# A change to a kernel

A Trainium2 kernel in raw Bass. Each change is traced through the code before it is run; then its result is given, and at the end why.

## The inputs

The reference program's inputs, by name, type and shape:

~~~text
L0_attn_x: float32 [4, 1024, 256]
L0_attn_w_attn: float32 [768, 256]
L0_attn_w_proj: float32 [256, 256]
L0_ffn_gate_w: float32 [8, 256]
L0_ffn_gate_b: float32 [8]
L0_ffn_expert_bias: float32 [8]
L0_ffn_w1: float32 [8, 256, 1024]
L0_ffn_b1: float32 [8, 1024]
L0_ffn_w2: float32 [8, 1024, 256]
L0_ffn_b2: float32 [8, 256]
~~~

## The kernel

This version passes the check below. Parts that the changes do not touch are left out, as marked.

~~~python
from contextlib import ExitStack
import concourse.bass as bass
from concourse import mybir
F32 = mybir.dt.float32
F16 = mybir.dt.float16
BF16 = mybir.dt.bfloat16
I32 = mybir.dt.int32
ALU = mybir.AluOpType
ACT = mybir.ActivationFunctionType
X_AX = mybir.AxisListType.X
B, T, D = 4, 1024, 256
NT = B * T
NC = NT // 128
CPB = T // 128
H = 16
E = 8
# ... lines 17 to 24 left out
C_ID, C_MASK, C_ME, C_MH, C_ONE, C_WT, C_SL, C_T, C_N = (0, 128, 256, 258, 266, 274, 282, 321, 322)
# ... lines 26 to 28 left out
        self.sem, self.n = sem, 0
    def up(self):
        self.n += 1
        return self.sem
def on(c):
    return 0 <= c < NC
# ... lines 35 to 38 left out
def program(nc, x, wall, wp, gb, eb, w1, b1, w2, b2, cst, cst2, tri, out):
    ctx = ExitStack()
    with ctx:
        def sb(name, shape, dt):
            return ctx.enter_context(nc.sbuf_tensor(name, shape, dt))
        def sem(name):
            return ctx.enter_context(nc.semaphore(name))
        PS = [ctx.enter_context(nc.psum_tensor(f"ps{i}", [128, 512], F32)) for i in range(8)]
        W = sb("W", [128, E * 8192], F16)
        ST = sb("ST", [128, 4096], F32)
        CT = sb("CT", [128, C_N], F32)
        XR = [sb(f"XR{i}", [128, 512], F32) for i in range(R)]
        xT = [sb(f"xT{i}", [128, 512], F16) for i in range(2)]
        WA = sb("WA", [128, 2, 2, 776], F16)
        AR = sb("AR", [128, 8960], F32)
        L = sb("L", [128, NC, E], F32)
        GBE = sb("GBE", [128, 2, E], F32)
        st6 = sb("st6", [128, 6], F32)
        mv = sb("mv", [128, 4, 2], F32)
        rsn = sb("rsn", [128, 2, 4, 2], F32)
        nv = sb("nv", [128, 4], F32)
        nr = sb("nr", [128, 2], F32)
        DN = sb("DN", [128, 16], F32)
        tri16 = sb("tri16", [128, 128], BF16)
        one16 = sb("one16", [128, 128], BF16)
        id16 = sb("id16", [128, 128], F16)
        B1 = sb("B1", [128, E, 8], F32)
# ... lines 66 to 72 stand in the diff
        EB = sb("EB", [128, E], F32)
        EH = sb("EH", [128, E], I32)
        SC = sb("SC", [128, E, 2], I32)
# ... lines 76 to 83 stand in the diff
        def cc(a, n, p=128):
            return CT[0:p, a:a + n]
# ... lines 86 to 93 stand in the diff
        Y32 = ar(6144, 256)
        YT2 = ar(6400, 256)
        XN = ar(6656, 256)
        V32 = [ar(6912 + 512 * i, 512).rearrange("p (h e) -> p h e", h=16) for i in range(2)]
        T32 = ar(7936, 512).rearrange("p (g h e) -> p g h e", g=2, h=8)
        WPF = ar(8448, 512).rearrange("p (k n) -> p k n", k=2)
        X16 = [t[:, 0:256].bitcast(F16) for t in XR]
# ... lines 101 to 113 stand in the diff
        R1 = VA[:, 0:256].rearrange("p (c e) -> p c e", e=E)
        R2 = VA[:, 256:512].rearrange("p (c e) -> p c e", e=E)
        O32 = VA[:, 512:768].rearrange("p (c e) -> p c e", e=E)
        TT = VA[:, 768:1032].rearrange("p (e c) -> p e c", e=E)
        PI = VA[:, 1032:1296].rearrange("p (e c) -> p e c", e=E)
        M1 = VA[:, 1296:1328]
        M2 = VA[:, 1328:1360]
        SLI = VA[:, 1360:1392].bitcast(I32)
        PLI = VA[:, 1392:1424].bitcast(I32)
        POSI = VA[:, 1424:1456].bitcast(I32)
        NSI = VA[:, 1456:1464].bitcast(I32)
# ... lines 125 to 130 left out
        EQS = VA[:, 0:624].bitcast(F16).rearrange("p (c s) -> p c s", c=32)
# ... lines 132 to 135 left out
        AO = [t[:, :].bitcast(F16).rearrange("p (c n) -> p c n", c=8) for t in XR[0:4]]
        wt = cc(C_WT, 8)
        NG = 4
        XG = [ar(i * 512, 512) for i in range(NG)]
        B2 = ar(2048, 2048)
        OUT = [ar(4096 + i * 256, 256) for i in range(3)]
        RB = [ar(4864 + i * 256, 256) for i in range(3)]
        es, es8, ids = (ar(6656 + i * NS, NS, I32) for i in range(3))
        XT16 = [ar(6144 + i * 256, 256, F16) for i in range(2)]
        H32 = [ST[:, i * 512:(i + 1) * 512] for i in range(2)]
        HH = [ST[:, 2048 + i * 256:2304 + i * 256].bitcast(F16) for i in range(4)]
        HL2 = [ST[:, 3072 + i * 256:3328 + i * 256].bitcast(F16) for i in range(4)]
        PT = PS[6][:, 0:256].bitcast(F16)
# ... lines 149 to 160 left out
        def weights(n):
            ex, i, q = n // 8, n % 8 // 4, n % 4
            src = staged(n, 1)
            if i == 0:
                o = ex * 8192 + q * 512
                return src, W[:, o:o + 512], W[:, o + 2048:o + 2560]
            o = ex * 8192 + 4096 + q * 1024
# ... lines 168 to 178 left out
            sem(n) for n in ("d_wall", "d_wp", "d_cst", "d_tri", "d_small", "d_cst2", "d_b2"))
        d_wm = [sem(f"d_wm{i}") for i in range(4)]
        d_ws = [sem(f"d_ws{i}") for i in range(4)]
        d_gat = [sem(f"d_gat{i}") for i in range(NG)]
        d_sca = [sem(f"d_sca{i}") for i in range(3)]
# ... lines 184 to 194 stand in the diff
            sem(n) for n in ("v_o16", "t_cnt", "v_es", "v_bo", "v_ao", "t_ids", "v_ids", "p_xg0"))
        v_rb, t_tx, a_tx, v_out, t_g2 = (sem(f"f_{n}") for n in ("rb", "ptx", "tx", "out", "g2"))
        t_g1, v_h, a_hh, v_hl, t_hd = (sem(f"f_{n}") for n in ("g1", "h", "hh", "hl", "hd"))
        dv, po = Count(sem("dv")), Count(sem("po"))
        def sync(e):
# ... lines 200 to 228 left out
            for p in range(NC + 5):
                c = p - 5
                if on(c):
                    e.wait_ge(S["res"], c + 1)
# ... lines 233 to 239 left out
                if on(c) and c + R < NC:
                    load_x(c + R)
                if p == NC:
                    e.wait_ge(v_wmx, NW)
                    e.dma_start(LC, cst2).then_inc(d_cst2, 16)
            e.dma_start(B2, b2).then_inc(d_b2, 16)
# ... lines 246 to 252 stand in the diff
            def xt(c):
                e.wait_ge(S["xl"], c + 1)
# ... lines 255 to 263 stand in the diff
            def x_part(c, l, k):
                return xT[c % 2][:, l * 256 + k * 128:l * 256 + (k + 1) * 128]
            def qk(c):
                e.wait_ge(S["xTc"], c + 1)
                if c == 0:
                    e.wait_ge(v_wa, 1)
                if c >= 1:
                    e.wait_ge(S["kt"], c)
# ... lines 272 to 275 left out
                            n += 1
                            a = e.matmul(PS[0][:, j * 128:(j + 1) * 128], WA[:, wl, k, j * 128:(j + 1) * 128],
                                         x_part(c, xl_, k), start=(n == 1), stop=(n == 6))
                a.then_inc(S["qk"], 1)
            def vg(c):
# ... lines 281 to 286 stand in the diff
                        n += 1
                        a = e.matmul(PS[1][:, 0:264], x_part(c, xl_, k), WA[:, wl, k, 512:776],
                                     start=(n == 1), stop=(n == 6))
                a.then_inc(S["vg"], 1)
            def ktr(c):
                e.wait_ge(S["phi"], c + 1)
# ... lines 293 to 317 stand in the diff
                e.wait_ge(S["t32"], n_state(c - 1))
                for g in range(2):
                    for i in range(2):
                        j = 2 * g + i
                        a = e.matmul(PS[5][:, j * 128:(j + 1) * 128], T32[:, g, 4 * i:4 * i + 4, :],
                                     QK[c % 2][:, g * 128:(g + 1) * 128], start=False, stop=True,
                                     skip_group_check=True)
                a.then_inc(S["in"], 1)
            def pv(c, i):
                e.wait_ge(s_[2 * i], c + 1)
                e.wait_ge(s_[2 * i + 1], c + 1)
                if i == 0:
                    e.wait_ge(S["vh"], c + 1)
                    if c >= 1:
                        e.wait_ge(S["y1"], c)
                for g in range(2):
                    for t in range(2):
                        for o in range(2):
                            j, b = 2 * g + i, 2 * t + o
                            a = e.matmul(PS[5][32 * b:32 * b + 32, j * 128:(j + 1) * 128],
                                         V32[c % 2][:, 8 * g + 4 * i + b, :],
                                         S32[2 * i + t][:, (2 * g + o) * 128:(2 * g + o + 1) * 128],
                                         start=(j == 0), stop=True, skip_group_check=True)
                a.then_inc(pv_[i], 1)
            def st(c):
                if c % CPB == CPB - 1:
                    return
                e.wait_ge(S["kt"], c + 1)
                e.wait_ge(S["vh"], c + 1)
                if n_state(c) > 1:
                    e.wait_ge(S["t32"], n_state(c) - 1)
                for g in range(2):
                    a = e.matmul(PS[6][:, g * 136:(g + 1) * 136], KT32[c % 2][:, g * 128:(g + 1) * 128],
                                 V32[c % 2][:, 8 * g:8 * g + 8, 0:17], start=(c % CPB == 0 and g == 0),
                                 stop=True, skip_group_check=True)
                a.then_inc(S["st"], 1)
            def yt1(c):
# ... lines 355 to 360 stand in the diff
                    a = e.transpose(PS[2][:, j * 128:(j + 1) * 128], YT1[:, j * 128:(j + 1) * 128], ID32)
                a.then_inc(S["yt1"], 1)
            def yt2(c):
                e.wait_ge(S["y"], c + 1)
                for k in range(2):
                    a = e.transpose(PS[2][:, k * 128:(k + 1) * 128], Y32[:, k * 128:(k + 1) * 128], ID32)
                a.then_inc(S["yt2"], 1)
            def pr(c):
                e.wait_ge(S["y2"], c + 1)
                if c == 0:
                    e.wait_ge(d_wp, 16)
                for k in range(2):
                    a = e.matmul(PS[2][:, 256:512], YT2[:, k * 128:(k + 1) * 128], WPF[:, k, :],
                                 start=(k == 0), stop=(k == 1))
                a.then_inc(S["pr"], 1)
            def counts():
                e.wait_ge(S["kt"], NC)
                e.wait_ge(p_tri, 1)
                e.wait_ge(v_o16, 2)
                e.matmul(PS[0][:, 0:256], tri16[:, :], O16, start=True, stop=True)
                e.wait_ge(p_one16, 1)
                e.matmul(PS[0][:, 256:512], one16[:, :], O16, start=True, stop=True).then_inc(t_cnt, 1)
            def mx(p):
                if p % 4 or not 1 <= p // 4 <= E:
# ... lines 385 to 425 stand in the diff
                    counts()
# ... lines 427 to 435 stand in the diff
                    e.wait_ge(v_ao, c // 8 + 1)
                a = e.matmul(PS[1][:, 0:NS], AO[c // 8][:, c % 8, :], BO[:, c, :], start=(c == 0), stop=(c == NC - 1))
            a.then_inc(t_ids, 1)
            def tx(s):
                e.wait_ge(d_gat[s % NG], 16 * (s // NG + 1))
                if s >= 1:
                    e.wait_ge(a_tx, s)
                x16 = XG[s % NG][:, 0:256].bitcast(F16)
                for i in range(4):
                    a = e.transpose(PT[:, i * 128:(i + 1) * 128], x16[:, i * 128:(i + 1) * 128], id16[:, :])
                a.then_inc(t_tx, 1)
# ... lines 447 to 450 left out
            def g1(s, f):
# ... lines 452 to 458 left out
                for k in range(2):
                    for wl, xl in ((0, 0), (0, 1), (1, 0)):
                        n += 1
                        off = wl * 2048 + k * 1024 + f * 128
                        a = e.matmul(dst, W[:, off:off + 57472][:, bass.ds(at[s], 128)],
                                     XT16[s % 2][:, xl * 256 + k * 128:xl * 256 + (k + 1) * 128],
# ... lines 465 to 467 left out
            def g2(s, f):
                h, fs = 2 * s + f // 4, slice(f % 4 * 128, f % 4 * 128 + 128)
# ... lines 470 to 473 left out
                off = 4096 + f * 512
                for src, w in ((HH, 512), (HL2, 256)):
                    a = e.matmul(PS[4 + s % 2][:, 0:w], src[h % 4][:, fs], W[:, off:off + 57344 + w][:, bass.ds(at[s], w)],
                                 start=(f == 0 and w == 512), stop=(f == 7), skip_group_check=True)
                if f == 3:
# ... lines 479 to 487 stand in the diff
                    g1(s, f)
                    if f == 2 and s + 1 < NS:
                        tx(s + 1)
                    if f == 4 and s + 1 < NS:
                        expert(s + 1)
                if t >= LAG:
                    g2((t - LAG) // 8, (t - LAG) % 8)
        def vector(e):
            e.wait_ge(d_wall, 16)
            e.tensor_tensor(SQ, WF, WF, ALU.mult).then_inc(v_sq, 1)
            def na(c):
# ... lines 499 to 506 left out
                if c >= 4:
                    e.wait_ge(S["nn"], c // 2 - 1)
                e.tensor_scalar(r_[:, 1], mv[:, c % 4 - 1:c % 4 + 1, 1], 1e-5, None, ALU.add).then_inc(dv.up(), 1)
                e.wait_ge(dv.sem, dv.n)
                e.tensor_scalar(r_[:, 2].bitcast(I32), r_[:, 1].bitcast(I32), 1, None,
                                ALU.logical_shift_right).then_inc(dv.up(), 1)
                e.wait_ge(dv.sem, dv.n)
                e.tensor_scalar(r_[:, 0].bitcast(I32), r_[:, 2].bitcast(I32), -1.0, float(0x5f3759df),
                                ALU.mult, ALU.add).then_inc(S["na"], 1)
            def nb(c):
                e.wait_ge(S["nn"], c // 2 + 1)
                if c >= 1:
                    e.wait_ge(S["xl"], c)
                e.tensor_scalar(XN, XR[c % R][:, 256:512], mv[:, c % 4, 0:1],
                                rsn[:, c // 2 % 2, 0, c % 2:c % 2 + 1],
                                ALU.subtract, ALU.mult).then_inc(S["nb"], 1)
# ... lines 523 to 530 stand in the diff
            e.tensor_scalar(ni[:, 0:1], nv[:, 2:3].bitcast(I32), 23, None, ALU.logical_shift_right).then_inc(dv.up(), 1)
            e.wait_ge(dv.sem, dv.n)
            e.tensor_scalar(ni[:, 0:1], ni[:, 0:1], 20, 240, ALU.max, ALU.min).then_inc(dv.up(), 1)
            e.wait_ge(dv.sem, dv.n)
            e.tensor_scalar(ni[:, 0:1], ni[:, 0:1], 1.0, None, ALU.add).then_inc(dv.up(), 1)
# ... lines 536 to 547 stand in the diff
            e.wait_ge(a_wa, 1)
            e.scalar_tensor_tensor(WA[:, 1, :, :], WF, sv(0), WA[:, 0, :, :], ALU.mult, ALU.subtract).then_inc(v_wa, 1)
            e.wait_ge(d_small, 48)
            e.tensor_reduce(BM[:, :], B1[:, :, :], X_AX, ALU.max, apply_absolute_value=True).then_inc(v_bm, 1)
            def largest_b1():
                e.wait_ge(t_bmx, 1)
                e.tensor_reduce(BMD[:, 8:9], PBX, X_AX, ALU.max).then_inc(dv.up(), 1)
                e.wait_ge(dv.sem, dv.n)
                e.tensor_scalar(BMD[:, 0:8], cc(C_ID, 8, 8), BMD[:, 8:9], None, ALU.mult).then_inc(v_bmd, 1)
            def exponent_b1():
                e.wait_ge(t_bma, 1)
                e.tensor_scalar(EB[:, :], PBA, 2.0 ** -47, 2.0 ** 113, ALU.max, ALU.min).then_inc(v_eb1, 1)
                e.wait_ge(v_eb1, 1)
                e.tensor_scalar(EB[:, :].bitcast(I32), EB[:, :].bitcast(I32), EXP, None,
                                ALU.bitwise_and).then_inc(dv.up(), 1)
                e.wait_ge(dv.sem, dv.n)
                e.tensor_scalar(EB[:, :].bitcast(I32), EB[:, :].bitcast(I32), float(1 << 23), None,
                                ALU.add).then_inc(dv.up(), 1)
                e.wait_ge(dv.sem, dv.n)
# ... lines 567 to 585 stand in the diff
                e.wait_ge(S["st"], n_state(c))
                if n_inter(c) > 0:
                    e.wait_ge(S["in"], n_inter(c))
                e.tensor_tensor(T32[:, :, :, 0:17], PS[6][:, 0:272].rearrange("p (g h e) -> p g h e", g=2, h=8),
                                mh, ALU.mult).then_inc(S["t32"], 1)
            def y(c):
# ... lines 592 to 594 left out
                e.tensor_scalar(d, o[:, :, 16:17], 1e-6, None, ALU.add).then_inc(dv.up(), 1)
# ... lines 596 to 600 left out
                e.tensor_tensor(Y32.rearrange("p (h e) -> p h e", h=16), o[:, :, 0:16],
                                d.broadcast_to((128, 16, 16)), ALU.mult).then_inc(S["y"], 1)
            def res(c):
                xb = XR[c % R]
                e.wait_ge(S["pr"], c + 1)
                e.tensor_tensor(xb[:, 256:512], PS[2][:, 256:512], xb[:, 256:512], ALU.add).then_inc(S["res"], 1)
            def w_max(n):
                if n >= NW:
                    return
                ex = n // 8
                e.wait_ge(d_wm[n % 4], 16 * (n // 4 + 1))
                e.tensor_reduce(MX8[:, n % 8 // 4, n % 4:n % 4 + 1], staged(n, 0), X_AX, ALU.max,
                                apply_absolute_value=True).then_inc(v_wmx, 1)
                if n % 8 == 7:
                    e.wait_ge(v_wmx, n + 1)
                    e.tensor_reduce(MX[:, ex, :], MX8[:, :, :], X_AX, ALU.max).then_inc(v_mx, 1)
            def largest(p):
# ... lines 618 to 624 stand in the diff
                ex = p // 4 - 1
                m = PMA
                e.wait_ge(t_mxa, ex + 1)
                e.tensor_scalar(m, PMA, 2.0 ** -47, 2.0 ** 113, ALU.max, ALU.min).then_inc(v_sc, 1)
                e.wait_ge(v_sc, 3 * ex + 1)
                e.tensor_scalar(m.bitcast(I32), m.bitcast(I32), EXP, None, ALU.bitwise_and).then_inc(v_sc, 1)
                e.wait_ge(v_sc, 3 * ex + 2)
                e.tensor_scalar(SC[:, ex, :], m.bitcast(I32), -1.0, 268.0 * 2 ** 23,
                                ALU.mult, ALU.add).then_inc(v_sc, 1)
            def scales_ffn():
                m, u = EM[:, :, :].bitcast(I32), float(1 << 23)
                e.wait_ge(v_sc, 3 * E)
                e.tensor_scalar(m, SC[:, :, :], -1.0, 268 * u, ALU.mult, ALU.add).then_inc(dv.up(), 1)
                e.wait_ge(dv.sem, dv.n)
                e.scalar_tensor_tensor(EH[:, :], m[:, :, 0], 9 * u, EB[:, :].bitcast(I32),
                                       ALU.add, ALU.max).then_inc(dv.up(), 1)
                e.wait_ge(dv.sem, dv.n)
                e.tensor_scalar(SB[:, :], EH[:, :], -1.0, 268 * u, ALU.mult, ALU.add)
                e.scalar_tensor_tensor(TAs[:, :, 0], m[:, :, 0], 117 * u, EH[:, :], ALU.add, ALU.subtract)
                e.scalar_tensor_tensor(TAs[:, :, 1], m[:, :, 1], -155 * u, EH[:, :], ALU.add,
                                       ALU.add).then_inc(dv.up(), 1)
                e.wait_ge(dv.sem, dv.n)
                e.tensor_scalar(TAs[:, :, :], TAs[:, :, :], u, 254 * u, ALU.max, ALU.min)
                e.tensor_tensor(B1S[:, :].rearrange("p (x f) -> p x f", x=E), B1[:, :, :],
                                SB[:, :].bitcast(F32).rearrange("p (x o) -> p x o", o=1).broadcast_to((128, E, 8)),
                                ALU.mult).then_inc(v_ffn, 1)
            def pick(c0, c1):
# ... lines 652 to 656 left out
                e.wait_ge(S["lg"], c1)
                e.tensor_tensor(r2, L[:, c0:c1, :], bm(GBE[:, 0, :], n), ALU.add).then_inc(dv.up(), 1)
                e.wait_ge(dv.sem, dv.n)
                e.tensor_tensor(r1, r2, bm(GBE[:, 1, :], n), ALU.add).then_inc(dv.up(), 1)
                e.wait_ge(dv.sem, dv.n)
                e.tensor_reduce(m1, r1, X_AX, ALU.max).then_inc(dv.up(), 1)
# ... lines 663 to 665 left out
                e.tensor_tensor(r2, r2, w, ALU.mult).then_inc(dv.up(), 1)
                e.wait_ge(dv.sem, dv.n)
                e.tensor_reduce(m2, r2, X_AX, ALU.max).then_inc(dv.up(), 1)
# ... lines 669 to 672 left out
            def bases():
                e.wait_ge(t_cnt, 1)
                e.tensor_copy(TT[:, :, 1:NC + 1],
# ... lines 676 to 678 left out
                e.tensor_tensor_scan(VA[:, 1032:1296], LC[:, D_RST:D_RST + 264], VA[:, 768:1032], 0.0,
                                     ALU.mult, ALU.add).then_inc(dv.up(), 1)
                e.wait_ge(dv.sem, dv.n)
                e.tensor_scalar(NSI, PI[:, :, NC], 127.0, None, ALU.add).then_inc(dv.up(), 1)
# ... lines 683 to 687 left out
                e.tensor_tensor_scan(CSF, cc(C_ONE, 8), NSF, 0.0, ALU.mult, ALU.add).then_inc(dv.up(), 1)
                e.wait_ge(dv.sem, dv.n)
                e.tensor_tensor(BAS, CSF, NSF, ALU.subtract).then_inc(dv.up(), 1)
                e.wait_ge(dv.sem, dv.n)
                e.tensor_scalar(BAS, BAS, 128.0, None, ALU.mult).then_inc(dv.up(), 1)
                e.wait_ge(dv.sem, dv.n)
            def ranks():
                e.tensor_tensor(PI[:, :, 0:NC], PI[:, :, 0:NC], bc(BAS, NC), ALU.add).then_inc(dv.up(), 1)
                e.wait_ge(dv.sem, dv.n)
                e.tensor_tensor(R1, PS[0][:, 0:256].rearrange("p (c e) -> p c e", e=E),
                                PI[:, :, 0:NC].rearrange("p e c -> p c e"), ALU.add).then_inc(dv.up(), 1)
                e.wait_ge(dv.sem, dv.n)
                e.tensor_tensor(R1, R1, O32, ALU.mult).then_inc(dv.up(), 1)
                e.wait_ge(dv.sem, dv.n)
                e.tensor_reduce(M1, R1, X_AX, ALU.add).then_inc(dv.up(), 1)
# ... lines 703 to 707 left out
                e.wait_ge(dv.sem, dv.n - 1)
                e.tensor_copy(M1, SLI).then_inc(dv.up(), 1)
                e.wait_ge(dv.sem, dv.n - 1)
                e.tensor_copy(M2, PLI).then_inc(dv.up(), 1)
# ... lines 712 to 745 stand in the diff
                if p == NC + 1:
                    pick(NC - 1, NC)
                if p == NC + 2:
                    bases()
                if p == NC + 3:
                    ranks()
            e.tensor_tensor(BO, EQS, bc(LC[:, D_ID:D_ID + 32], NS), ALU.mult).then_inc(v_bo, 1)
            for g in range(4):
                e.wait_ge(d_scr[g], 16 * (NC // R))
                e.tensor_tensor(AO[g], bm(LC[:, D_P:D_P + 128], 8), bc(M2[:, 8 * g:8 * g + 8], 128),
                                ALU.is_equal).then_inc(v_ao, 1)
            e.tensor_tensor(GE, bc(cc(C_SL, NS), 7), bm(CSF[:, 0:7], NS), ALU.is_ge).then_inc(dv.up(), 1)
            e.wait_ge(dv.sem, dv.n)
            e.tensor_reduce(ESF, GE, X_AX, ALU.add).then_inc(dv.up(), 1)
            e.wait_ge(t_ids, 1)
            pid = PS[1][:, 0:NS]
            e.tensor_scalar(IDZ, pid, 0.0, 2048.0, ALU.is_equal, ALU.mult).then_inc(dv.up(), 1)
            e.wait_ge(dv.sem, dv.n)
            e.scalar_tensor_tensor(IDP, pid, 0.0, IDZ, ALU.is_gt, ALU.subtract).then_inc(dv.up(), 1)
            e.wait_ge(dv.sem, dv.n)
            e.scalar_tensor_tensor(ids[:, :], pid, 2048.0, IDP, ALU.add, ALU.subtract).then_inc(v_ids, 1)
            e.tensor_copy(es[:, :], ESF)
            e.tensor_scalar(es8[:, :], ESF, 8192.0, None, ALU.mult).then_inc(v_es, 1)
# ... lines 769 to 773 left out
            def bias(s, q):
# ... lines 775 to 781 left out
                e.scalar_tensor_tensor(H32[h % 2].rearrange("p (f n) -> p f n", f=4),
                                       PS[h % 4][:, :].rearrange("p (f n) -> p f n", f=4),
                                       TAs[:, :, 0][:, bass.ds(at[s], 1)].bitcast(F32), b,
                                       ALU.mult, ALU.add).then_inc(v_h, 1)
            def low(h):
# ... lines 787 to 792 left out
                e.scalar_tensor_tensor(HL2[h % 4], H32[h % 2], 0.0, HH[h % 4], ALU.max, ALU.subtract).then_inc(v_hl, 1)
            def rest(s):
# ... lines 795 to 799 left out
                e.tensor_tensor(RB[s % 3], XG[s % NG][:, 256:512], B2[:, bass.ds(at[s] * 256, 256)],
                                ALU.add).then_inc(v_rb, 1)
            def add_up(s):
# ... lines 803 to 807 left out
                e.scalar_tensor_tensor(OUT[s % 3], PS[4 + s % 2][:, 0:256], ta, RB[s % 3],
                                       ALU.mult, ALU.add).then_inc(dv.up(), 1)
                e.wait_ge(dv.sem, dv.n)
                e.scalar_tensor_tensor(OUT[s % 3], PS[4 + s % 2][:, 256:512], ta, OUT[s % 3],
                                       ALU.mult, ALU.add).then_inc(v_out, 1)
# ... lines 813 to 825 left out
        def scalar(e):
            e.wait_ge(v_sv, 1)
            e.activation(WA[:, 0, :, :], WF, ACT.Copy, scale=sv(0)).then_inc(a_wa, 1)
            def xh(c):
                e.wait_ge(S["nb"], c + 1)
                e.activation(X16[c % R][:, 0:256], XN, ACT.Copy).then_inc(S["xh"], 1)
            def xTc(c):
                e.wait_ge(S["xt"], c + 1)
                if c >= 2:
                    e.wait_ge(S["vg"], c - 1)
# ... lines 836 to 854 stand in the diff
            def vh(c):
                e.wait_ge(S["vg"], c + 1)
                if c == 0:
                    e.wait_ge(p_v32, 1)
# ... lines 859 to 867 stand in the diff
                    e.wait_ge(S["yt1"], c)
                e.activation(YT1, PS[5][:, :], ACT.Copy).then_inc(S["y1"], 1)
            def y2(c):
                e.wait_ge(S["yt2"], c + 1)
                if c >= 1:
                    e.wait_ge(S["pr"], c)
                e.activation(YT2, PS[2][:, 0:256], ACT.Copy).then_inc(S["y2"], 1)
            def w_hi(n):
                if not 0 <= n < NW:
                    return
                src, hi_, _ = weights(n)
                e.wait_ge(a_wsc, n + 1)
                e.activation(hi_, src, ACT.Copy).then_inc(a_whi, 1)
            def w_scale(n):
# ... lines 882 to 884 left out
                e.wait_ge(v_sc, 3 * (n // 8 + 1))
                e.wait_ge(d_ws[n % 4], 16 * (n // 4 + 1))
                e.activation(src, src, ACT.Copy,
                             scale=SC[:, n // 8, n % 8 // 4:n % 8 // 4 + 1].bitcast(F32)).then_inc(a_wsc, 1)
            for p in range(NC + 5):
                if on(p - 4):
                    y1(p - 4)
                if on(p - 2):
# ... lines 893 to 909 stand in the diff
                    relu(p - 1)
                    exp(p - 1)
            def tx(s):
                e.wait_ge(t_tx, s + 1)
                if s >= 2:
                    e.wait_ge(t_g1, 2 * (s - 2) + 2)
                e.activation(XT16[s % 2], PT, ACT.Copy).then_inc(a_tx, 1)
            def high(h):
# ... lines 918 to 923 left out
                e.activation(HH[h % 4], H32[h % 2], ACT.Relu).then_inc(a_hh, 1)
            tx(0)
            for s in range(NS):
                if s + 1 < NS:
                    tx(s + 1)
                high(2 * s)
                high(2 * s + 1)
        def gpsimd(e):
            e.memset(ONF, 1.0).then_inc(p_ones, 1)
            e.wait_ge(d_cst, 16)
            e.tensor_copy(id16[:, :], cc(C_ID, 128)).then_inc(p_id, 1)
            def nn(c):
                r_ = rsn[:, c // 2 % 2, :, :]
                e.wait_ge(S["na"], c // 2 + 1)
                for k in range(3):
                    m = 1.0 if k < 2 else float(2 ** XSH)
                    e.tensor_tensor(nr[:, :], r_[:, 0], r_[:, 0], ALU.mult).then_inc(po.up(), 1)
                    e.wait_ge(po.sem, po.n)
                    e.tensor_tensor(nr[:, :], nr[:, :], r_[:, 1], ALU.mult).then_inc(po.up(), 1)
                    e.wait_ge(po.sem, po.n)
                    e.tensor_scalar(nr[:, :], nr[:, :], -0.5 * m, 1.5 * m, ALU.mult, ALU.add).then_inc(po.up(), 1)
                    e.wait_ge(po.sem, po.n)
                    a = e.tensor_tensor(r_[:, 0], r_[:, 0], nr[:, :], ALU.mult)
                    if k < 2:
                        a.then_inc(po.up(), 1)
                        e.wait_ge(po.sem, po.n)
                a.then_inc(S["nn"], 1)
            def xl(c):
                e.wait_ge(S["xh"], c + 1)
# ... lines 953 to 963 stand in the diff
                    return
                src, hi, lo_ = weights(n)
                e.wait_ge(a_whi, n + 1)
                e.tensor_tensor(lo_, src, hi, ALU.subtract).then_inc(p_wlo, 1)
            for p in range(NC + 5):
                if on(p) and p % 2 == 0:
                    nn(p + 1)
                if p == 1:
                    for v in V32:
# ... lines 973 to 979 stand in the diff
                if on(p - 2):
                    km(p - 2)
                if on(p):
                    xl(p)
                w_lo(2 * (p - 5) + 1)
            e.wait_ge(pv_[1], NC)
# ... lines 986 to 988 left out
            for c in range(NC - R, NC):
# ... lines 990 to 1015 left out
def kernel(**inputs):
# ... lines 1017 to 1035 left out
    cst[:, C_ID:C_ID + 128] = np.eye(128)
    cst[:, C_MASK:C_MASK + 128] = i[None, :] >= i[:, None]
    cst[:, C_ME:C_ME + 2] = (i[:, None] // 16 % 2) == np.arange(2)[None]
# ... lines 1039 to 1059 left out
~~~

## The check

Each version is built for the chip and then run in the instruction-level simulator with its race detector on. The run must end, and the outputs must be finite and agree with the reference within bounds. A version can fail by a data race, a semaphore race, a deadlock, NaN or inf, wrong values, a read of memory that it has not written, or a refusal by the build. The simulator fills memory that was never written with NaN and refuses most reads of bytes that still belong to an earlier tile.

## Change 1, to the kernel above

~~~diff
--- before.py
+++ after.py
@@ -66,7 +66,8 @@
         B1S = sb("B1S", [128, E * 8], F32)
         MX8 = sb("MX8", [128, 2, 4], F32)
         MX = sb("MX", [128, E, 2], F32)
-        MM = sb("MM", [1, E, 2], F32)
+        MM = sb("MM", [2, E], F32)
+        MMD = sb("MMD", [2, E, 2], F32)
         BM = sb("BM", [128, E], F32)
         BMD = sb("BMD", [8, 9], F32)
         EM = sb("EM", [128, E, 2], F32)
@@ -76,8 +77,8 @@
         SB = sb("SB", [128, E], I32)
         TAs = sb("TAs", [128, E, 2], I32)
         ni = sb("ni", [128, 4], I32)
-        SI = sb("SI", [128, 4], I32)
-        SV = sb("SV", [128, 4], I32)
+        SI = sb("SI", [128, 2], I32)
+        SV = sb("SV", [128, 2], I32)
         def ar(a, n, dt=F32):
             v = AR[:, a:a + n]
             return v if dt == F32 else v.bitcast(dt)
@@ -86,8 +87,7 @@
         def sv(i):
             return SV[:, i:i + 1].bitcast(F32)
         QK = [ar(512 * i, 512) for i in range(2)]
-        HL = [ar(1024 + 512 * i, 512, F16).rearrange("p (s n) -> p s n", s=2) for i in range(2)]
-        KM = [ar(2048 + 512 * i, 512, F16).rearrange("p (o s n) -> p o s n", o=2, s=2) for i in range(2)]
+        QM = [ar(2048 + 512 * i, 512).rearrange("p (g o n) -> p g o n", g=2, o=2) for i in range(2)]
         S32 = [ar(3072 + 512 * i, 512) for i in range(4)]
         KT32 = [ar(5120 + 256 * i, 256) for i in range(2)]
         YT1 = ar(5632, 512)
@@ -101,13 +101,15 @@
         WF = ar(0, 1552).rearrange("p (k n) -> p k n", k=2)
         SQ = ar(1552, 1552).rearrange("p (k n) -> p k n", k=2)
         ONF = ar(3200, 128)
+        ON2 = ar(1552, 128)[0:2, :]
         TRI = ar(3328, 128)
         ID32 = cc(C_ID, 128)
-        PMX = PS[7][0:1, 256:512].rearrange("p (i n) -> p i n", i=2)
-        PMA = PS[7][:, 0:2]
-        PBX = PS[2][0:8, 0:128]
-        PBA = PS[2][:, 128:136]
-        PX = PS[7][:, 0:256].bitcast(F16)
+        PSC = [PS[i] for i in (2, 3, 4, 7)]
+        PMX = PS[1][0:2, 264:392]
+        PMA = PS[1][:, 392:394]
+        PBX = PS[7][0:8, 0:128]
+        PBA = PS[7][:, 128:136]
+        PX = PS[0][:, 256:512].bitcast(F16)
         msk = cc(C_MASK, 128).rearrange("p (o n) -> p o n", o=1).broadcast_to((128, 4, 128))
         mh = cc(C_MH, 8).rearrange("p (o h z) -> p o h z", o=1, z=1).broadcast_to((128, 2, 8, 17))
         VA = ST[:, 0:2048]
@@ -184,11 +186,11 @@
         p_ones, p_id, p_one16, p_tri, p_v32 = (sem(n) for n in ("p_ones", "p_id", "p_one16", "p_tri", "p_v32"))
         t_bmx, v_bmd, t_bma, v_eb1 = (sem(n) for n in ("t_bmx", "v_bmd", "t_bma", "v_eb1"))
         v_sq, t_sq, v_sv, a_wa, v_wa, v_bm = (sem(n) for n in ("v_sq", "t_sq", "v_sv", "a_wa", "v_wa", "v_bm"))
-        names = ("na", "nn", "nb", "xh", "xl", "xt", "xTc", "qk", "relu", "exp", "phi", "hi", "lo", "km", "ktr", "kt",
+        names = ("na", "nn", "nb", "xh", "xl", "xt", "xTc", "qk", "relu", "exp", "phi", "km", "sc", "ktr", "kt",
                  "vg", "vh", "lg", "in", "st", "t32", "y1", "yt1", "y", "yt2", "y2", "pr", "res")
         S = {n: sem(f"s_{n}") for n in names}
         s_ = [sem(f"s_s{i}") for i in range(4)]
-        sc_, pv_ = ([sem(f"s_{n}{i}") for i in range(2)] for n in ("sc", "pv"))
+        pv_ = [sem(f"s_pv{i}") for i in range(2)]
         v_wmx, a_wsc, a_whi, p_wlo = (sem(n) for n in ("v_wmx", "a_wsc", "a_whi", "p_wlo"))
         v_mx, t_mx, v_mm, t_mxa, v_sc, v_ffn = (sem(n) for n in ("v_mx", "t_mx", "v_mm", "t_mxa", "v_sc", "v_ffn"))
         v_o16, t_cnt, v_es, v_bo, v_ao, t_ids, v_ids, p_xg0 = (
@@ -246,7 +248,7 @@
         def tensor(e):
             e.wait_ge(p_ones, 1)
             e.wait_ge(v_sq, 1)
-            for n0, n1, bank in ((0, 512, 0), (512, 776, 1)):
+            for n0, n1, bank in ((0, 512, 3), (512, 776, 4)):
                 for k in range(2):
                     a = e.matmul(PS[bank][:, 0:n1 - n0], ONF, SQ[:, k, n0:n1], start=(k == 0), stop=(k == 1))
             a.then_inc(t_sq, 1)
@@ -255,9 +257,7 @@
                 if c == 0:
                     e.wait_ge(p_id, 1)
                 if c >= 1:
-                    e.wait_ge(S["xTc"], c)
-                if c // 4 >= 1:
-                    e.wait_ge(v_sc, 3 * (c // 4))
+                    e.wait_ge(S["phi"], c)
                 for i in range(4):
                     a = e.transpose(PX[:, i * 128:(i + 1) * 128], X16[c % R][:, i * 128:(i + 1) * 128], id16[:, :])
                 a.then_inc(S["xt"], 1)
@@ -281,6 +281,8 @@
                 if c >= 1:
                     e.wait_ge(S["lg"], c)
                     e.wait_ge(S["vh"], c)
+                if (c + 1) // 4 >= 1:
+                    e.wait_ge(v_sc, 3 * ((c + 1) // 4))
                 n = 0
                 for k in range(2):
                     for xl_, wl in ((0, 0), (0, 1), (1, 0)):
@@ -293,25 +295,22 @@
                 for g in range(2):
                     a = e.transpose(PS[0][:, g * 128:(g + 1) * 128], QK[c % 2][:, 256 + g * 128:384 + g * 128], ID32)
                 a.then_inc(S["ktr"], 1)
-            def scores(c, i):
+            def scores(c):
                 e.wait_ge(S["km"], c + 1)
-                if i == 0:
-                    if c >= 1:
-                        e.wait_ge(s_[2], c)
-                        e.wait_ge(s_[3], c)
+                if c == 0:
+                    e.wait_ge(v_sv, 1)
+                    e.wait_ge(v_eb1, 1)
                 else:
-                    e.wait_ge(s_[0], c + 1)
-                    e.wait_ge(s_[1], c + 1)
-                for b in range(4):
-                    g, o = b // 2, b % 2
-                    for n, (kl, ql) in enumerate(((0, 0), (0, 1), (1, 0))):
-                        for t in range(2):
-                            r0 = 32 * (2 * i + t)
-                            a = e.matmul(PS[3 + t][:, b * 128:(b + 1) * 128],
-                                         KM[c % 2][r0:r0 + 32, o, kl, g * 128:(g + 1) * 128],
-                                         HL[c % 2][r0:r0 + 32, ql, g * 128:(g + 1) * 128],
-                                         start=(n == 0), stop=(n == 2))
-                a.then_inc(sc_[i], 1)
+                    for r in range(4):
+                        e.wait_ge(s_[r], c)
+                if c >= 2:
+                    e.wait_ge(S["res"], c - 1)
+                for g in range(2):
+                    for r in range(4):
+                        rows = slice(32 * r, 32 * r + 32)
+                        a = e.matmul(PSC[r][:, g * 256:(g + 1) * 256], QK[c % 2][rows, 256 + g * 128:384 + g * 128],
+                                     QM[c % 2][rows, g], start=True, stop=True)
+                a.then_inc(S["sc"], 1)
             def inter(c):
                 if c % CPB == 0:
                     return
@@ -355,6 +354,7 @@
                 e.wait_ge(S["y1"], c + 1)
                 if c == 0:
                     e.wait_ge(v_eb1, 1)
+                e.wait_ge(s_[0], min(c + 2, NC))
                 if c >= 1:
                     e.wait_ge(S["res"], c)
                 for j in range(4):
@@ -385,41 +385,44 @@
                     return
                 ex = p // 4 - 1
                 e.wait_ge(v_mx, ex + 1)
-                e.wait_ge(S["xTc"], min(p, NC))
-                for i in range(2):
-                    a = e.transpose(PMX[:, i, :], MX[:, ex, i:i + 1], ID32)
-                a.then_inc(t_mx, 1)
+                e.wait_ge(S["vh"], min(p - 1, NC))
+                e.wait_ge(S["lg"], min(p - 1, NC))
+                e.transpose(PMX, MX[:, ex, :], ID32).then_inc(t_mx, 1)
             def mxa(p):
                 if p % 4 or not 1 <= p // 4 <= E:
                     return
                 ex = p // 4 - 1
                 e.wait_ge(v_mm, ex + 1)
-                e.matmul(PMA, cc(C_MASK, 128, 1), MM[:, ex, :], start=True, stop=True).then_inc(t_mxa, 1)
+                if ex == 0:
+                    e.wait_ge(p_one16, 1)
+                e.matmul(PMA, ON2, MMD[:, ex, :], start=True, stop=True).then_inc(t_mxa, 1)
             for p in range(NC + 5):
                 if on(p - 3):
-                    scores(p - 3, 0)
+                    scores(p - 3)
+                    st(p - 3)
+                if on(p - 2):
+                    ktr(p - 2)
+                if on(p - 1):
+                    xt(p - 1)
+                mx(p)
+                if p == 2:
+                    e.wait_ge(v_bmd, 1)
+                    e.matmul(PBA, ONF[0:8, :], BMD[:, 0:8], start=True, stop=True).then_inc(t_bma, 1)
                 if on(p - 4):
                     yt1(p - 4)
-                if on(p - 1):
-                    xt(p - 1)
                 if on(p - 3):
-                    st(p - 3)
                     pv(p - 3, 0)
-                    scores(p - 3, 1)
-                if on(p - 2):
-                    ktr(p - 2)
+                mxa(p)
                 if on(p - 3):
                     inter(p - 3)
-                mx(p)
                 if on(p - 4):
                     yt2(p - 4)
                 if on(p - 1):
                     qk(p - 1)
-                mxa(p)
+                if on(p - 4):
+                    pr(p - 4)
                 if on(p - 1):
                     vg(p - 1)
-                if on(p - 4):
-                    pr(p - 4)
                 if on(p - 3):
                     pv(p - 3, 1)
                 if p == NC + 2:
@@ -427,9 +430,6 @@
                 if p == 1:
                     e.wait_ge(v_bm, 1)
                     e.transpose(PBX, BM[:, :], ID32).then_inc(t_bmx, 1)
-                if p == 2:
-                    e.wait_ge(v_bmd, 1)
-                    e.matmul(PBA, ONF[0:8, :], BMD[:, 0:8], start=True, stop=True).then_inc(t_bma, 1)
             e.wait_ge(v_bo, 1)
             for c in range(NC):
                 if c % 8 == 0:
@@ -479,9 +479,9 @@
                     a.then_inc(t_hd, 1)
                 if f == 7:
                     a.then_inc(t_g2, 1)
-            tx(0)
             e.wait_ge(v_es, 1)
             expert(0)
+            tx(0)
             for t in range(8 * NS + LAG):
                 s, f = t // 8, t % 8
                 if s < NS:
@@ -523,8 +523,8 @@
             na(0)
             na(1)
             e.wait_ge(t_sq, 1)
-            e.tensor_reduce(nv[:, 0:1], PS[0][:, :], X_AX, ALU.max)
-            e.tensor_reduce(nv[:, 1:2], PS[1][:, 0:264], X_AX, ALU.max).then_inc(dv.up(), 1)
+            e.tensor_reduce(nv[:, 0:1], PS[3][:, :], X_AX, ALU.max)
+            e.tensor_reduce(nv[:, 1:2], PS[4][:, 0:264], X_AX, ALU.max).then_inc(dv.up(), 1)
             e.wait_ge(dv.sem, dv.n)
             e.tensor_tensor(nv[:, 2:3], nv[:, 0:1], nv[:, 1:2], ALU.max).then_inc(dv.up(), 1)
             e.wait_ge(dv.sem, dv.n)
@@ -536,12 +536,8 @@
             e.wait_ge(dv.sem, dv.n)
             e.tensor_scalar(ni[:, 0:1], ni[:, 0:1], 1, None, ALU.logical_shift_right).then_inc(dv.up(), 1)
             e.wait_ge(dv.sem, dv.n)
-            e.tensor_scalar(ni[:, 2:3], ni[:, 0:1], 59, None, ALU.max).then_inc(dv.up(), 1)
             e.tensor_scalar(SI[:, 0:1], ni[:, 0:1], -1.0, 205.0, ALU.mult, ALU.add)
-            e.tensor_scalar(SI[:, 3:4], ni[:, 0:1], 39.0, None, ALU.add)
-            e.wait_ge(dv.sem, dv.n)
-            e.tensor_scalar(SI[:, 1:2], ni[:, 2:3], 2.0, -19.0, ALU.mult, ALU.add)
-            e.tensor_scalar(SI[:, 2:3], ni[:, 2:3], -1.0, 200.0, ALU.mult, ALU.add).then_inc(dv.up(), 1)
+            e.tensor_scalar(SI[:, 1:2], ni[:, 0:1], 39.0, None, ALU.add).then_inc(dv.up(), 1)
             e.wait_ge(dv.sem, dv.n)
             e.tensor_scalar(SV[:, :], SI[:, :], 23, None, ALU.logical_shift_left).then_inc(v_sv, 1)
             nb(0)
@@ -567,19 +563,12 @@
             def phi(c):
                 e.wait_ge(S["exp"], c + 1)
                 e.scalar_tensor_tensor(QK[c % 2], PS[0][:, :], 1.0, QK[c % 2], ALU.min, ALU.add).then_inc(S["phi"], 1)
-            def lo(c):
-                e.wait_ge(S["hi"], c + 1)
-                if c >= 2:
-                    e.wait_ge(S["km"], c - 1)
-                e.scalar_tensor_tensor(HL[c % 2][:, 1, :], QK[c % 2], sv(2), HL[c % 2][:, 0, :],
-                                       ALU.mult, ALU.subtract).then_inc(S["lo"], 1)
             def s_mask(c, r):
-                e.wait_ge(sc_[r // 2], c + 1)
+                e.wait_ge(S["sc"], c + 1)
                 if c >= 1:
                     e.wait_ge(pv_[r // 2], c)
-                e.scalar_tensor_tensor(S32[r].rearrange("p (b n) -> p b n", b=4),
-                                       PS[3 + r % 2][:, :].rearrange("p (b n) -> p b n", b=4),
-                                       sv(1), msk, ALU.mult, ALU.mult).then_inc(s_[r], 1)
+                e.tensor_tensor(S32[r].rearrange("p (b n) -> p b n", b=4),
+                                PSC[r][:, :].rearrange("p (b n) -> p b n", b=4), msk, ALU.mult).then_inc(s_[r], 1)
             def t32(c):
                 if c % CPB == CPB - 1:
                     return
@@ -618,7 +607,10 @@
                 if p % 4 or not 1 <= p // 4 <= E:
                     return
                 e.wait_ge(t_mx, p // 4)
-                e.tensor_reduce(MM[:, p // 4 - 1, :], PMX, X_AX, ALU.max).then_inc(v_mm, 1)
+                m = MM[:, p // 4 - 1:p // 4]
+                e.tensor_reduce(m, PMX, X_AX, ALU.max).then_inc(dv.up(), 1)
+                e.wait_ge(dv.sem, dv.n)
+                e.tensor_scalar(MMD[:, p // 4 - 1, :], cc(C_ID, 2, 2), m, None, ALU.mult).then_inc(v_mm, 1)
             def scale(p):
                 if p % 4 or not 1 <= p // 4 <= E:
                     return
@@ -712,34 +704,31 @@
                 e.wait_ge(dv.sem, dv.n - 1)
                 e.tensor_tensor(EQS, bm(cc(C_SL, NS), NC), bc(M1, NS), ALU.is_equal).then_inc(dv.up(), 1)
                 e.wait_ge(dv.sem, dv.n)
-            for p in range(NC + 6):
-                if on(p - 5):
-                    res(p - 5)
+            for p in range(NC + 5):
                 if on(p - 2):
                     phi(p - 2)
                 if p == 2:
                     largest_b1()
-                if p == 3:
-                    exponent_b1()
                 if on(p - 3):
                     s_mask(p - 3, 0)
                     s_mask(p - 3, 1)
+                largest(p)
                 if on(p - 4):
                     y(p - 4)
-                if on(p - 2):
-                    lo(p - 2)
                 if on(p - 3):
                     s_mask(p - 3, 2)
                     s_mask(p - 3, 3)
-                largest(p)
-                if on(p - 3):
                     t32(p - 3)
+                scale(p)
                 if on(p) and p > 0:
                     nb(p)
                 w_max(2 * p)
+                if p == 2:
+                    exponent_b1()
                 if on(p + 2):
                     na(p + 2)
-                scale(p)
+                if on(p - 4):
+                    res(p - 4)
                 w_max(2 * p + 1)
                 if p == NC:
                     pick(0, NC - 1)
@@ -836,19 +825,17 @@
                 e.activation(xT[c % 2][:, :], PX, ACT.Copy).then_inc(S["xTc"], 1)
             def relu(c):
                 e.wait_ge(S["qk"], c + 1)
+                if c >= 2:
+                    e.wait_ge(S["sc"], c - 1)
                 if n_inter(c - 2) > 0:
                     e.wait_ge(S["in"], n_inter(c - 2))
-                e.activation(QK[c % 2], PS[0][:, :], ACT.Relu, scale=sv(3)).then_inc(S["relu"], 1)
+                e.activation(QK[c % 2], PS[0][:, :], ACT.Relu, scale=sv(1)).then_inc(S["relu"], 1)
             def exp(c):
                 e.wait_ge(S["relu"], c + 1)
-                e.activation(PS[0][:, :], PS[0][:, :], ACT.Exp, scale=sv(3)).then_inc(S["exp"], 1)
-            def hi(c):
-                e.wait_ge(S["phi"], c + 1)
-                if c >= 2:
-                    e.wait_ge(sc_[1], c - 1)
-                e.activation(HL[c % 2][:, 0, :], QK[c % 2], ACT.Copy, scale=sv(2)).then_inc(S["hi"], 1)
+                e.activation(PS[0][:, :], PS[0][:, :], ACT.Exp, scale=sv(1)).then_inc(S["exp"], 1)
             def kt(c):
                 e.wait_ge(S["ktr"], c + 1)
+                e.wait_ge(S["xt"], min(c + 2, NC))
                 if n_state(c - 2) > 0:
                     e.wait_ge(S["st"], n_state(c - 2))
                 e.activation(KT32[c % 2], PS[0][:, 0:256], ACT.Copy).then_inc(S["kt"], 1)
@@ -859,9 +846,9 @@
                 if c >= 2:
                     e.wait_ge(pv_[1], c - 1)
                 e.activation(V32[c % 2][:, :, 0:16], PS[1][:, 0:256].rearrange("p (h e) -> p h e", h=16), ACT.Copy,
-                             scale=sv(3)).then_inc(S["vh"], 1)
+                             scale=sv(1)).then_inc(S["vh"], 1)
             def lg(c):
-                e.activation(L[:, c, :], PS[1][:, 256:264], ACT.Copy, scale=sv(3)).then_inc(S["lg"], 1)
+                e.activation(L[:, c, :], PS[1][:, 256:264], ACT.Copy, scale=sv(1)).then_inc(S["lg"], 1)
             def y1(c):
                 e.wait_ge(pv_[1], c + 1)
                 if c >= 1:
@@ -893,17 +880,15 @@
                     vh(p - 2)
                     lg(p - 2)
                 w_scale(2 * (p - 5))
+                if on(p - 2):
+                    kt(p - 2)
                 if on(p - 1):
                     xTc(p - 1)
-                if on(p - 2):
-                    hi(p - 2)
                 w_hi(2 * (p - 5))
                 w_scale(2 * (p - 5) + 1)
-                if on(p - 2):
-                    kt(p - 2)
-                w_hi(2 * (p - 5) + 1)
                 if on(p - 4):
                     y2(p - 4)
+                w_hi(2 * (p - 5) + 1)
                 if on(p):
                     xh(p)
                 if on(p - 1):
@@ -953,11 +938,12 @@
                 x16 = X16[c % R]
                 e.tensor_tensor(x16[:, 256:512], XN, x16[:, 0:256], ALU.subtract).then_inc(S["xl"], 1)
             def km(c):
-                e.wait_ge(S["lo"], c + 1)
+                e.wait_ge(S["phi"], c + 1)
                 if c >= 2:
-                    e.wait_ge(sc_[1], c - 1)
+                    e.wait_ge(S["sc"], c - 1)
                 for o in range(2):
-                    a = e.tensor_scalar(KM[c % 2][:, o], HL[c % 2][:, :, 256:512], cc(C_ME + o, 1), None, ALU.mult)
+                    a = e.tensor_scalar(QM[c % 2][:, :, o, :], QK[c % 2][:, 0:256].rearrange("p (g n) -> p g n", g=2),
+                                        cc(C_ME + o, 1), None, ALU.mult)
                 a.then_inc(S["km"], 1)
             def w_lo(n):
                 if not 0 <= n < NW:
@@ -973,7 +959,9 @@
                         e.memset(v[:, :, 16:17], 1.0)
                         e.memset(v[:, :, 17:32], 0.0)
                     e.memset(T32[:, :, :, :], 0.0).then_inc(p_v32, 1)
-                    e.memset(one16[:, :], 1.0).then_inc(p_one16, 1)
+                    e.memset(one16[:, :], 1.0)
+                    e.wait_ge(t_sq, 1)
+                    e.memset(ON2, 1.0).then_inc(p_one16, 1)
                     e.wait_ge(d_tri, 16)
                     e.tensor_copy(tri16[:, :], TRI).then_inc(p_tri, 1)
                 w_lo(2 * (p - 5))
~~~

### Trace

**Step 1, inventory.**
- Buffers: `MM` becomes [2,E], `MMD` [2,E,2] is new, and `SI`/`SV` shrink to 2 columns. `HL` and `KM` go. `QM` takes AR 2048..3071 as fp32, and `ON2` is AR 1552..1679, rows 0..1.
- PSUM: `PSC` is banks 2,3,4,7. `PMX`/`PMA` move to bank 1, `PBX`/`PBA` to bank 7, `PX` to the upper half of bank 0, and the norm matmuls to banks 3,4.
- Semaphores: `hi`, `lo` and the two `sc_` go; one `sc` comes.
- PE: `xt`, `vg`, `scores`, `yt1`, `mx`, `mxa`, the loop order and the place of `tx(0)`.
- Vector: `nv` source banks, scale integers, `s_mask`, `largest`, loop order, `res` at p-4.
- ACT: `relu`, `exp`, `kt`, `vh`, `lg` and the loop order.
- Pool: `km` masks Q; `ON2` memset after `t_sq`.

**Step 2, scaling and head layout.** Is a scale lost? Old `SV[2]` has exponent 200-m and old `SV[1]` has 2m-19. Taken unbiased they are 73-m and 2m-146, so the two products by `sv(2)` and one by `sv(1)` cancel. New `SV[1]` is the old `SV[3]`, and its printed users were renamed. `SI[:, 0:1]` has no increment, but the next Vector write carries one, and Vector's queue is FIFO.
For heads: rows 32r..32r+31 hold head pair 8g+2r+o. `QM[rows, g]` is [32,2,128] and lands at columns (2g+o)*128. `pv` reads `S32[2i+t]` at (2g+o)*128 with head 8g+4i+2t+o, which is the same head at r=2i+t. Masking Q instead of K zeroes the same products.

**Step 3, row tiles.** The Trainium skill's PSUM page forbids different row tiles writing one bank together. `PSC[r]` gives rows 32r their own bank. In one bank g=0 and g=1 use disjoint columns and each is a complete `start=True, stop=True`, so clearing the bits loses no sum.

**Step 4, bank 2.** It is shared by scores r=0, `yt1`, `yt2` and `pr`. At p=4 PE does scores(1), then `yt1(0)`, which waits `s_[0]>=2`: `s_mask(1,0)` has read the bank. `yt2` waits `y`, `pr` waits `y2`. At p=5 scores(2) waits `res>=1`, so `res(0)` has read 256:512. In the middle, p=20: scores(17) waits `res>=16`, and `res(15)` is Vector p=19. Last, p=35: `yt1(31)` waits `s_[0]>=min(33,32)=32`. Every crossing of engines is waited.

**Step 5, banks 3, 4, 7 at the start.** scores(0) waits `v_sv`, which follows both `nv` reductions, and `v_eb1`, whose first increment is the op that reads `PBA`. Later scores wait all four `s_[r]>=c`. `PBX` is written at the end of PE p=1 and read by `largest_b1`. `PBA` waits `v_bmd`, after that read. Does `exponent_b1` at p=2 arrive before PE p=3? Its `t_bma` comes from PE p=2 and no scores precede it.

**Step 6, bank 0.** `xt(c)` writes 256:512 while Vector could read phi(c-1): the wait `phi>=c` closes it. ACT `kt(c-1)` could read 0:256 while `xt(c)` writes, but `kt` waits `xt>=min(c+1,NC)` in that numbering. At p=4 `kt(2)` waits `xt>=4`, and `xt(3)` stands in PE p=4 after `ktr(2)`. At p=33 `kt(31)` waits 32, already met. `qk(c)` waits `xTc>=c+1` and `kt>=c`. The removed `xTc>=c` wait in `xt` is implied through phi(c-1), exp, relu, qk(c-1).

**Step 7, bank 1.** At p=4 `mx` waits `vh>=3` and `lg>=3`: ACT has finished reading vg(2). `largest` reads `PMX`; `mxa` waits `v_mm>=1`, after it. `scale` works on `PMA` in three ops. vg(3) waits `v_sc>=3*(4//4)=3`. At p=32 vg(31) waits 24, matching ex=7. ACT `vh(3)` follows vg(3). PE writes nothing else to bank 1 between.

**Step 8, values of the new maximum.** `MX[:, ex, :]` is [128,2], transposed to [2,128]; the reduction gives `MM` [2,1]. `MMD` is the 2x2 identity times the per-partition scalar, ordered by `dv`. `ON2` (2x128) times `MMD` broadcasts value i to column i. Both contraction operands start at partition 0. Vector reads one PSUM operand at most, here and in `s_mask`.

**Step 9, reused SBUF.** `ON2` lies in `SQ`; Pool waits `t_sq`, and PE waits `p_one16` before its first read. one16's memset has no increment, yet completion of the later Pool memset needs every core, each in its own order. `XG[3]` covers `ON2` later; Pool first waits `pv_[1]>=NC`, after mxa(32) on PE. `QM` also covers `SQ`: km(0) follows phi(0), hence qk(0), after `t_sq`. `ONF` and `TRI` overlap `S32[0]`: s_mask(0,0) needs `sc`, which needs `v_eb1` and km(0).
For reuse, km(c) waits `sc>=c-1`. relu(c) waits `sc>=c-1`, which covers scores and km of c-2, and `in` covers `inter`; qk already waited `kt`.

**Step 10, a cycle?** Take p=4.
- PE: scores(1), st(1), ktr(2), xt(3), mx, yt1(0), pv0(1), mxa, inter(1), yt2(0), qk(3), pr(0), vg(3), pv1(1).
- Vector: phi(2), s_mask(1,0..1), largest, y(0), s_mask(1,2..3), t32(1), scale, nb(4), w_max(8), na(6), res(0), w_max(9).
- ACT: y1(0), vh(2), lg(2), kt(2), xTc(3), y2(0), xh(4), relu(3), exp(3).

ktr(2) needs phi(2), from exp(2) of ACT p=3. yt1 needs s_mask(1,0), before `largest`. mxa needs `largest`, which precedes y. t32(1) needs inter(1), which waits t32(0) only. scale needs mxa, and vg needs scale. pr needs y2, which needs yt2. No arrow turns back. At p=5 ACT's w_scale(0) needs `v_sc>=3`, met at p=4; Pool's w_lo(0) before km(3) needs w_hi(0), behind xTc(4), and xt(4) needs xl(4) of Pool p=4. This runs too. Weight-load waits on sync are left out.

**Step 11, ends.** `res(31)` is Vector p=35, inside range(37). counts at PE p=34 needs pick at Vector p=33. `tx(0)` after `expert(0)` now also waits for `v_es`, which Vector raises after `v_ids`, without needing PE's tx. SBUF shrinks or grows by tens of bytes.

**Step 12, weighing.** No fault survives. The riskiest new access is bank 2, shared by scores and the output transposes, closed by `e.wait_ge(s_[0], min(c + 2, NC))` and `e.wait_ge(S["res"], c - 1)`. Residual doubt lies in left-out lines. The forecast is a pass.

Verdict before the run: it passes the check (chance of passing: 86 in 100).

### Result

The version passed the check. It also gave the right result on a Trainium2 chip.

## Why change 1 passed

A near version failed with a data race:

~~~text
PsumBankConflict: PSUM bank conflict (core 0): Activation READ(ps1) and the earlier PE WRITE(ps1) both use PSUM bank 1, partitions 0-31, and nothing orders them: the earlier instruction is PE instruction #39 and engine Activation is only synchronized with PE instructions through #38.
Prior Instruction I-97 :  PE Matmult wait:S[v_bm]>=1 out=[dt.float32@ps1_set+264:[[512, 8], [1, 128]]] in=[dt.float32@CT_set:[[322, 128], [1, 128]], dt.float32@BM_set:[[8, 128], [1, 8]]] start_tensor_calc=True stop_tensor_calc=True is_transpose=True tile_size=(128, 32) tile_position=(0, 0)  update:S[t_bmx]++1
[cut]
~~~

From that version to this one (the hunks that bear on the fault; 6 others are left out):

~~~diff
--- before.py
+++ after.py
@@ -108,6 +108,6 @@
         PMX = PS[1][0:2, 264:392]
         PMA = PS[1][:, 392:394]
-        PBX = PS[1][0:8, 264:392]
-        PBA = PS[1][:, 400:408]
+        PBX = PS[7][0:8, 0:128]
+        PBA = PS[7][:, 128:136]
         PX = PS[0][:, 256:512].bitcast(F16)
         msk = cc(C_MASK, 128).rearrange("p (o n) -> p o n", o=1).broadcast_to((128, 4, 128))
@@ -298,4 +300,5 @@
                 if c == 0:
                     e.wait_ge(v_sv, 1)
+                    e.wait_ge(v_eb1, 1)
                 else:
                     for r in range(4):
@@ -383,4 +386,6 @@
                 ex = p // 4 - 1
                 e.wait_ge(v_mx, ex + 1)
+                e.wait_ge(S["vh"], min(p - 1, NC))
+                e.wait_ge(S["lg"], min(p - 1, NC))
                 e.transpose(PMX, MX[:, ex, :], ID32).then_inc(t_mx, 1)
             def mxa(p):
~~~

The easiest place to break was a small setup product sharing a PSUM bank with a pipeline stage. In the near version `PBX` was `PS[1][0:8, 264:392]`. At p == 1, PE runs vg(0) into bank 1 and then `e.transpose(PBX, BM[:, :], ID32)`. That transpose waits only for `v_bm`. ACT waits for vg(0) and reads bank 1, so nothing orders the read with the transpose. The message names the transpose as PE #39, with ACT synchronized only through #38. The reader is likely `vh(0)` and #38 likely vg(0)'s last matmul. Disjoint columns do not help: by the Trainium skill's PSUM page, two engines collide by bank and quadrant, not by address.

Here `PBX = PS[7][0:8, 0:128]` and `PBA = PS[7][:, 128:136]` take bank 7. Its first pipeline user is scores(0), which now has `e.wait_ge(v_eb1, 1)`. The first increment of `v_eb1` is carried by the op that reads `PBA`, and `largest_b1` reads `PBX` before PE may write `PBA`.

`PMX` and `PMA` stay in bank 1. `mx` therefore waits for `vh` and `lg` up to `min(p - 1, NC)`, and vg waits for `v_sc` before writing again. How each of these waits fails when missing was not run.

The trace in hindsight. The forecast was right. Steps 5 and 7 decided it: bank 7 is closed by `v_eb1`, bank 1 by the `vh`, `lg` and `v_sc` waits. The recounts agree: at p=4 `vh>=3` and `v_sc>=3`, at p=32 `v_sc>=24`, and at p=35 `s_[0]>=32`. Step 12 ranked bank 2 as the riskiest access, while the near run failed in bank 1. The pass settles the doubt about the weight-load waits on sync, which step 10 left aside as unseen, and about the other left-out lines as far as the simulator goes; the separate chip run gave the right result.

To carry over. When a setup transpose or matmul is moved into another PSUM bank, list every engine that still reads that bank from the preceding pipeline stage, and find the wait that holds the new PE write behind each reader, even where the columns are disjoint.
